# Start-up ordering of the shared projection bank in the slot-pipelined phase one of a hand-synchronised two-layer graph block

A Trainium2 kernel in raw Bass, reviewed for correctness before it was run.

## The reference

~~~python
import numpy as np
import jax
import jax.numpy as jnp
def _softmax(x, axis=-1):
    return jax.nn.softmax(x, axis=axis)
def _gelu(x):
    return jax.nn.gelu(x, approximate=True)
def _silu(x):
    return jax.nn.silu(x)
def _sigmoid(x):
    return jax.nn.sigmoid(x)
def _layernorm(x, axis=-1, eps=1e-05):
    m = jnp.mean(x, axis=axis, keepdims=True)
    v = jnp.var(x, axis=axis, keepdims=True)
    return (x - m) / jnp.sqrt(v + eps)
def _scatter_add(tgt, idx, src, axis=0):
    return tgt.at[idx].add(src)
def _segment_sum(src, seg, n):
    return jax.ops.segment_sum(src, seg, n)
kernel_name = 'mk_adj_resnorm_d2_adj_r2_051084'
def setup_inputs(seed: int=0):
    np.random.seed(seed)
    _w = jnp.asarray
    def _rec_inputs():
        import jax
        import jax.numpy as jnp
        _gk = jax.random.key(seed)
        x = 7.22e-05 + 1 * jax.random.normal(jax.random.fold_in(_gk, 1), (128, 128, 512), jnp.float32)
        _w = (1.0 + jnp.arange(128, dtype=jnp.float32)) ** (-0.5)
        _w = _w / _w.mean()
        _pij = jnp.clip(0.125 * _w[:, None] * _w[None, :], 0.0, 1.0)
        _a = jax.random.uniform(jax.random.fold_in(_gk, 2), (128, 128, 128)) < _pij
        _a = jnp.logical_or(_a, jnp.swapaxes(_a, -1, -2))
        _a = jnp.logical_or(_a, jnp.eye(128, dtype=bool))
        _af = _a.astype(jnp.float32)
        _af = _af * jax.random.uniform(jax.random.fold_in(_gk, 3), (128, 128, 128), jnp.float32, 0.05, 4.42607)
        adj = _af
        return (x, adj)
    x, adj = _rec_inputs()
    def _L0_gnn_setup():
        import jax, jax.numpy as jnp
        import numpy as np
        NUM_HEADS = 16
        key = jax.random.key(seed)
        ks = jax.random.split(key, 7)
        B, N, D = (16, 256, 512)
        return {'x': jax.random.normal(ks[0], (B, N, D), dtype=jnp.float32), 'spatial_encoding': jax.random.normal(ks[1], (B, N, N), dtype=jnp.float32), 'edge_encoding': jax.random.normal(ks[2], (B, N, N), dtype=jnp.float32), 'Wq': jax.random.normal(ks[3], (D, D), dtype=jnp.float32) * D ** (-0.5), 'Wk': jax.random.normal(ks[4], (D, D), dtype=jnp.float32) * D ** (-0.5), 'Wv': jax.random.normal(ks[5], (D, D), dtype=jnp.float32) * D ** (-0.5), 'Wo': jax.random.normal(ks[6], (D, D), dtype=jnp.float32) * D ** (-0.5)}
    _L0_gnn_all = _L0_gnn_setup()
    _L0_gnn_in = {k: v for k, v in _L0_gnn_all.items() if k in ('Wq', 'Wk', 'Wv', 'Wo')}
    del _L0_gnn_all
    def _L1_gnn_setup():
        import jax, jax.numpy as jnp
        import numpy as np
        B, N, H, E = (64, 256, 512, 4)
        BN_EPS = 1e-05
        key = jax.random.key(seed)
        ks = jax.random.split(key, 6)
        x = jax.random.normal(ks[0], (B, N, H), dtype=jnp.float32)
        adj = jax.random.uniform(ks[1], (B, N, N), dtype=jnp.float32)
        stdv = 1.0 / np.sqrt(H)
        expert_w = jax.random.uniform(ks[2], (E, H, H), minval=-stdv, maxval=stdv, dtype=jnp.float32)
        r_std = 1.0 / np.sqrt(H)
        router_w = jax.random.uniform(ks[3], (H, E), minval=-r_std, maxval=r_std, dtype=jnp.float32)
        router_b = jax.random.uniform(ks[4], (E,), minval=-r_std, maxval=r_std, dtype=jnp.float32)
        bn_gamma = jnp.ones((E, H), dtype=jnp.float32)
        bn_beta = jnp.zeros((E, H), dtype=jnp.float32)
        return {'x': x, 'adj': adj, 'router_w': router_w, 'router_b': router_b, 'expert_w': expert_w, 'bn_gamma': bn_gamma, 'bn_beta': bn_beta}
    _L1_gnn_all = _L1_gnn_setup()
    _L1_gnn_in = {k: v for k, v in _L1_gnn_all.items() if k in ('router_w', 'router_b', 'expert_w', 'bn_gamma', 'bn_beta')}
    del _L1_gnn_all
    return {'x': x, 'adj': adj, 'L0_gnn_Wq': _L0_gnn_in['Wq'], 'L0_gnn_Wk': _L0_gnn_in['Wk'], 'L0_gnn_Wv': _L0_gnn_in['Wv'], 'L0_gnn_Wo': _L0_gnn_in['Wo'], 'L1_gnn_router_w': _L1_gnn_in['router_w'], 'L1_gnn_router_b': _L1_gnn_in['router_b'], 'L1_gnn_expert_w': _L1_gnn_in['expert_w'], 'L1_gnn_bn_gamma': _L1_gnn_in['bn_gamma'], 'L1_gnn_bn_beta': _L1_gnn_in['bn_beta']}
def reference(x, adj, L0_gnn_Wq, L0_gnn_Wk, L0_gnn_Wv, L0_gnn_Wo, L1_gnn_router_w, L1_gnn_router_b, L1_gnn_expert_w, L1_gnn_bn_gamma, L1_gnn_bn_beta):
    import jax
    import jax.numpy as jnp
    def _L0_gnn_ref(x, spatial_encoding, edge_encoding, Wq, Wk, Wv, Wo):
        import jax, jax.numpy as jnp
        import numpy as np
        NUM_HEADS = 16
        B, N, D = x.shape
        H = NUM_HEADS
        hd = D // H
        scale = D ** (-0.5)
        def split_heads(t):
            return t.reshape(B, N, H, hd).transpose(0, 2, 1, 3)
        q = split_heads(x @ Wq.T)
        k = split_heads(x @ Wk.T)
        v = split_heads(x @ Wv.T)
        bias = (spatial_encoding + edge_encoding)[:, None]
        a = jnp.einsum('bhnd,bhmd->bhnm', q, k) * scale + bias
        row_nonzero = jnp.any(a != 0, axis=-1, keepdims=True)
        a = jnp.where(row_nonzero, a, -jnp.inf)
        p = jax.nn.softmax(a, axis=-1)
        p = jnp.where(jnp.isnan(p), 0.0, p)
        o = jnp.einsum('bhnm,bhmd->bhnd', p, v)
        o = o.transpose(0, 2, 1, 3).reshape(B, N, D)
        return o @ Wo.T
    def _L1_gnn_ref(x, adj, router_w, router_b, expert_w, bn_gamma, bn_beta):
        import jax, jax.numpy as jnp
        import numpy as np
        B, N, H, E = (64, 256, 512, 4)
        BN_EPS = 1e-05
        scores = x.mean(axis=1) @ router_w + router_b
        top1 = jnp.argmax(scores, axis=-1)
        n_exp = expert_w.shape[0]
        W = expert_w[top1]
        support = jnp.einsum('bnh,bhk->bnk', x, W)
        out = jnp.einsum('bnm,bmk->bnk', adj, support)
        s = jax.ops.segment_sum(out.sum(axis=1), top1, num_segments=n_exp)
        ss = jax.ops.segment_sum((out * out).sum(axis=1), top1, num_segments=n_exp)
        cnt = jax.ops.segment_sum(jnp.ones_like(top1, dtype=out.dtype), top1, num_segments=n_exp) * out.shape[1]
        cnt = jnp.maximum(cnt, 1.0)[:, None]
        mean = s / cnt
        var = ss / cnt - mean * mean
        m = mean[top1][:, None, :]
        inv = jax.lax.rsqrt(var[top1][:, None, :] + BN_EPS)
        y = (out - m) * inv * bn_gamma[top1][:, None, :] + bn_beta[top1][:, None, :]
        return jax.nn.relu(y)
    x = _layernorm(x + _L0_gnn_ref(x, adj, adj, L0_gnn_Wq, L0_gnn_Wk, L0_gnn_Wv, L0_gnn_Wo), axis=-1)
    x = _layernorm(x + _L1_gnn_ref(x, adj, L1_gnn_router_w, L1_gnn_router_b, L1_gnn_expert_w, L1_gnn_bn_gamma, L1_gnn_bn_beta), axis=-1)
    return x
_drawn_inputs = setup_inputs
def setup_inputs(seed=0):
    import zlib
    import numpy as np
    out = dict(_drawn_inputs(seed))
    spreads = {'L1_gnn_bn_gamma': (1.0, 0.2), 'L1_gnn_bn_beta': (0.0, 0.1)}
    factors = {}
    for name, (base, spread) in spreads.items():
        noise = np.random.default_rng([zlib.crc32(name.encode()), seed]).standard_normal(out[name].shape)
        drawn = base * np.exp(spread * noise) if base else spread * noise
        out[name] = jnp.asarray(drawn.astype(out[name].dtype))
    for name, factor in factors.items():
        out[name] = (out[name] * factor).astype(out[name].dtype)
    return out
~~~

## The kernel before

This version failed with a data race:

~~~text
PsumBankConflict: PSUM bank conflict (core 0): Activation READ(bank4) and the earlier PE WRITE(bank4) both use PSUM bank 4, partitions 0-31, and nothing orders them: the earlier instruction is PE instruction #30 and engine Activation is only synchronized with PE instructions through #12. Two engines may not access one 2048-byte PSUM bank within the same 32-partition quadrant at the same time, reads included and whether or not their bytes overlap (here partitions 0-127 on PE and 0-127 on Activation): the bank is one single-ported RAM per partition and the hardware does not arbitrate. On trn2 the NEFF runs to completion and NRT reports TRAINIUM_NC_ERROR_TYPE_PSUM_COLLISION (NRT_EXEC_COMPLETED_WITH_ERR, code 1004), a colliding read can return corrupted data and a colliding Activation or DVE write is mostly dropped; measured for every pairing of a PE write, an Activation read or write and a DVE read or write in one block, clean across quadrants and across banks. Order the two with a semaphore wait, or put them on different banks. (neuron-cc's scheduler fences such pairs, in a pass concourse does not run; Tile serializes the accesses to each PSUM bank.)
Prior Instruction I-2199 :  PE Matmult out=[dt.float32@bank4_set:[[512, 128], [1, 512]]] in=[dt.float32r@xT_hi_set+512:[[4096, 128], [1, 512]], dt.float32r@wq_lo_set+640:[[2048, 128], [1, 128]]] start_tensor_calc=False stop_tensor_calc=False tile_size=(128, 128) tile_position=(0, 0) 
[cut]
~~~

Parts that the change does not touch are left out, as marked.

~~~python
from contextlib import ExitStack
import concourse.bass as bass
from concourse import mybir
from concourse.alu_op_type import AluOpType as ALU
F32 = mybir.dt.float32
F32R = mybir.dt.float32r
I32 = mybir.dt.int32
ACT = mybir.ActivationFunctionType
AX = mybir.AxisListType
P = 128
HEADS = 16
EPS = 1e-5
def graph_block_program(nc, x, xT, adj, adjT, wqT, wkT, wvT, woT, router_w, router_b, expert_w,
                        gamma, beta, out):
    B, N, D = x.shape
    E = router_w.shape[2]
    C = D // P
    HPC = HEADS // C
    HD = D // HEADS
    HALF_SCALE = 0.5 * float(D) ** -0.5
    assert N == P and HD == 32 and C == 4 and B % 8 == 0 and B >= 32
    x1_dram = nc.dram_tensor("x1_scratch", (P, B, D), F32, kind="Internal").ap()
    expert_hi_dram = nc.dram_tensor("expert_hi_scratch", (E, P, C, D), F32, kind="Internal").ap()
    expert_lo_dram = nc.dram_tensor("expert_lo_scratch", (E, P, C, D), F32, kind="Internal").ap()
    conv_dram = nc.dram_tensor("conv_scratch", (P, B, D), F32, kind="Internal").ap()
    with ExitStack() as ctx:
        def sem(name):
            return ctx.enter_context(nc.semaphore(name))
        expert_of = ctx.enter_context(nc.sbuf_tensor("expert_of", [1, B], I32))
        moments = ctx.enter_context(nc.sbuf_tensor("moments", [P, E * 2 * D], F32))
        ident = ctx.enter_context(nc.sbuf_tensor("ident", [P, P], F32))
        constants = ctx.enter_context(nc.sbuf_tensor("constants", [P, 2], F32))
        ones, minus_half = constants[:, 0:1], constants[:, 1:2]
        bank = [ctx.enter_context(nc.psum_tensor(f"bank{i}", [P, 512], F32)) for i in range(8)]
# ... lines 35 to 37 left out
        def sb(name, shape, dt=F32):
            return p1.enter_context(nc.sbuf_tensor(name, shape, dt))
# ... lines 40 to 99 left out
        conv_done = sem("conv_done")
        qk_copied = sem("qk_copied")
        v_copied = sem("v_copied")
        probT_copied = sem("probT_copied")
# ... lines 104 to 134 left out
        SLOT_LOOP_START, SLOT_LOOP_END, SLOT_END = 8, B - 16, B + 5
# ... lines 136 to 154 left out
            return (u + k) % m
        Y = P + 1
        READY = 4 + E
        phase_one = ExitStack()
        block = phase_one.enter_context(nc.Block())
        @block.sync
        def _(sp):
            def load_xT(pair):
                wait(sp, x_split, pair)
                sp.dma_start(xT_in[:, :, :], xT[:, bass.ds(pair, 1), :].rearrange(
                    "p g (c n) -> p (g c) n", c=C)).then_inc(ld_xT, 16)
            for i, (k, w) in enumerate(zip("vqko", (wvT, wqT, wkT, woT))):
                if i == 1:
                    load_xT(0)
                    sp.dma_start(conv[:, :, :].rearrange("p k d -> p (k d)"), xT[:, 1, :]).then_inc(ld_xT1, 16)
                if i >= 2:
                    sp.wait_ge(w_split, i - 1)
                sp.dma_start(prob[:, i % 2, :, :].rearrange("p h m -> p (h m)"),
                             w).then_inc(ld_w[i], 16)
            for dst, src in ((rw[:, :, :], router_w), (rb[:, :], router_b.unsqueeze(0))):
                sp.dma_start(dst, src).then_inc(ld_const, 16)
            def slot(i, u, side, live):
                t = i * 4 + u
                b = t - 3
                if live(b):
                    wait(sp, x1_ready, b + 1)
                    par = pv_mod(u, -3, 2)
                    sp.dma_start(x1_dram[:, bass.ds(b, 1), :].rearrange("p b d -> p (b d)"),
                                 x1[:, par, :]).then_inc(st_x1[par], 16)
                b = t - 5
                if live(b):
                    wait(sp, conv_copied, b + 1)
                    sp.dma_start(conv_dram[:, bass.ds(b, 1), :].rearrange("p b d -> p (b d)"),
                                 conv[:, 0, :]).then_inc(st_conv, 16)
                b = t + 1
                if live(b):
                    par = (u + 1) % 2
                    wait(sp, biased, HPC * (b - 1))
                    sp.dma_start(adj_in[:, par, :], adj[bass.ds(b, 1), :, :].rearrange(
                        "b n m -> n (b m)")).then_inc(ld_adj[par], 16)
                b = t - 2
                if live(b):
                    par = u % 2
                    wait(sp, y_done, b - 1)
                    sp.dma_start(adjT_in[:, par, 0:P], adjT[:, bass.ds(b, 1), :].rearrange(
                        "m b n -> m (b n)")).then_inc(ld_adjT[par], 16)
                b = t - 4
                if live(b):
                    wait(sp, expert_known, b + 1)
                    e = sp.value_load(expert_of[0:1, bass.ds(b, 1)], min_val=0, max_val=E - 1)
                    if isinstance(b, int) and b == 0:
                        sp.wait_ge(st_expert, 32 * E)
                    wait(sp, conv_done, b)
                    sp.dma_start(expert_hi[:, :, :].bitcast(F32), expert_hi_dram[bass.ds(e, 1), :, :, :].rearrange(
                        "e p c d -> p (e c) d")).then_inc(ld_hi, 16)
                    sp.dma_start(expert_lo[:, :, :].bitcast(F32), expert_lo_dram[bass.ds(e, 1), :, :, :].rearrange(
                        "e p c d -> p (e c) d")).then_inc(ld_lo, 16)
                b = t - 1
                if live(b):
                    wait(sp, residual_added, b)
                    sp.dma_start(x_in[:, :], x[bass.ds(b, 1), :, :].rearrange(
                        "b n d -> n (b d)")).then_inc(ld_x, 16)
                if u >= 2:
                    pair = i * 2 + u + 3
                    if live(2 * pair):
                        load_xT(pair)
                if isinstance(t, int) and -2 <= t <= E - 2:
                    e = t + 2
                    if e >= 1:
                        sp.wait_ge(expert_split, e)
                        sp.dma_start(expert_hi_dram[e - 1, :, :, :],
                                     expert_hi[:, :, :].bitcast(F32)).then_inc(st_expert, 16)
                        sp.dma_start(expert_lo_dram[e - 1, :, :, :],
                                     expert_lo[:, :, :].bitcast(F32)).then_inc(st_expert, 16)
                    if e < E:
                        sp.dma_start(moments[:, 0:C * D], expert_w[:, e * C * D:(e + 1) * C * D]
                                     ).then_inc(ld_expert, 16)
            run_slots(sp, slot, -4)
            for par in range(2):
                sp.wait_ge(st_x1[par], 16 * (B // 2))
            sp.wait_ge(st_conv, 16 * B)
        @block.gpsimd
        def _(pool):
            pool.memset(ident[:, :], 0.0).then_inc(pool_zeroed, 1)
            pool.memset(adjT_in[:, :, P:P + 1], 1.0 / N).then_inc(pool_ready, 1)
            pool.memset(ones[:, :], 1.0).then_inc(pool_ready, 1)
            pool.memset(minus_half[:, :], -0.5).then_inc(pool_ready, 1)
            for e in range(E):
                pool.memset(rank[:, e:e + 1], float(E - e)).then_inc(pool_ready, 1)
            pool.wait_ge(pool_zeroed, 1)
            pool.affine_select(out=ident[:, :], in_=ident[:, :], compare_op=ALU.not_equal, fill=1.0,
                               base=0, pattern=[[-1, P]], channel_multiplier=1).then_inc(pool_ready, 1)
            pool.wait_ge(pool_ready, READY - 1)
            def split_xT(pair, par, at, staged):
                if isinstance(pair, int) and pair == 1:
                    pool.wait_ge(ld_xT1, 16)
                else:
                    wait(pool, ld_xT, 16 * (pair if not isinstance(pair, int) or pair else 1))
                if at == 0:
                    wait(pool, v_done, 2 * pair - 4)
                    wait(pool, qk_done, 4 * pair - 8)
                pool.sem_inc(pool_passed)
                part = slice(2 * P * at, 2 * P * at + 2 * P)
                pool.tensor_copy(xT_hi[:, par, :, part], staged).then_inc(x_rounded, 1)
                wait(pool, x_rounded, pair + 1)
                pool.tensor_tensor(xT_lo[:, par, :, part], staged,
                                   xT_hi[:, par, :, part].bitcast(F32), ALU.subtract).then_inc(x_split, 1)
            split_xT(0, 0, 0, xT_in[:, :, :])
            split_xT(1, 0, 1, conv[:, :, :].rearrange("p k (c n) -> p (k c) n", c=C // 2))
            def slot(i, u, side, live):
                t = i * 4 + u
                b = t - 5
                if live(b):
                    if isinstance(b, int) and b == 0:
                        pool.wait_ge(moments_cleared, 1)
                    wait(pool, squared, b + 1)
                    e = pool.value_load(expert_of[0:1, bass.ds(b, 1)], min_val=0, max_val=E - 1)
                    wait(pool, moments_added, b)
                    acc = moments[:, bass.ds(e * 2 * D, 2 * D)]
                    pool.tensor_tensor(acc, acc, conv[:, :, :].rearrange("p k d -> p (k d)"),
                                       ALU.add).then_inc(moments_added, 1)
                if u >= 2:
                    pair = i * 2 + u + 2
                    if live(2 * pair) and (not isinstance(t, int) or pair >= 2):
                        split_xT(pair, side, u - 2, xT_in[:, :, :])
                if live(t - 2):
                    wait(pool, var_ready, t - 1)
                    pool.tensor_tensor(rstd[:, :], var_eps[:, :], minus_half[:, 0:1],
                                       ALU.pow).then_inc(rstd_made, 1)
            run_slots(pool, slot, -4)
        @block.tensor
        def _(pe):
            def mm(dst, lhsT, rhs, start, stop):
                return pe.matmul(dst, lhsT, rhs, start=start, stop=stop)
            def mm3(dst, lhs, rhs):
                n = len(lhs)
                for i, ((lh, ll), (rh, rl)) in enumerate(zip(lhs, rhs)):
                    mm(dst, lh, rh, i == 0, False)
                    mm(dst, lh, rl, False, False)
                    last = mm(dst, ll, rh, False, i == n - 1)
                return last
            pe.wait_ge(pool_ready, READY)
            pe.wait_ge(w_split, 3)
            def slot(i, u, side, live):
                t = i * 4 + u
                quad_live = live(4 * (i + 1)) if isinstance(t, int) else True
                def scores():
                    if not live(t):
                        return
                    wait(pe, qk_copied, 2 * C * (i + 1))
                    wait(pe, biased, HPC * t)
                    wait(pe, probT_copied, C * (t - 1))
                    for c in range(C):
                        for h in range(HPC):
                            rows = slice(HD * h, HD * h + HD)
                            last = mm(ps_heads[h][:, c * P:(c + 1) * P], graph_units(side, u, rows, c, 0),
                                      graph_units(side, u, rows, c, 1), True, True)
                    last.then_inc(scores_done, 1)
                def project(k, c, dst):
                    if not quad_live:
                        return
                    wait(pe, x_split, 2 * (i + 2))
                    nxt = (side + 1) % 2
                    mm3(dst[:, :],
                        [(w_hi[k][:, j, c * P:(c + 1) * P], w_lo[k][:, j, c * P:(c + 1) * P]) for j in range(C)],
                        [(xT_hi[:, nxt, j, :], xT_lo[:, nxt, j, :]) for j in range(C)]).then_inc(qk_done, 1)
                def turn(c):
                    b = t - 1
                    if not live(b):
                        return
                    if c == 0:
                        wait(pe, normalised, b + 1)
                        if live(t):
                            wait(pe, biased, HPC * (t + 1))
                        wait(pe, probT_copied, C * b)
                    for h in range(HPC):
                        last = pe.transpose(ps_heads[c][:, h * P:(h + 1) * P],
                                            prob[:, pv_mod(u, -1, 2), HPC * c + h, :], ident[:, :])
                    last.then_inc(turned, 1)
                def times_v(c):
                    b = t - 1
                    if not live(b):
                        return
                    if c == 0:
                        wait(pe, v_copied, b + 1)
                        wait(pe, y_split, b - 1)
                    wait(pe, probT_copied, C * b + c + 1)
                    for h in range(HPC):
                        col = (HPC * c + h) * HD
                        last = mm(ps_c[HD * h:HD * h + HD, c * P:(c + 1) * P],
                                  v[:, pv_mod(u, -1, 4), col:col + HD], probT[:, HPC * c + h, :], True, True)
                    if c == C - 1:
                        last.then_inc(pv_done, 1)
                scores()
                copied = 2 * C * (i + 1) + 2 * u
                if quad_live:
                    if live(t - 5):
                        wait(pe, squared, t - 4)
                    else:
                        wait(pe, v_copied, t + 2)
                project("q", u, ps_a)
                if quad_live:
                    if live(t - 3):
                        wait(pe, residual_added, t - 2)
                    else:
                        wait(pe, qk_copied, copied)
                project("k", u, ps_b)
                b = t + 2
                if live(b):
                    xpar, at = (side + (u + 2) // 4) % 2, (u + 2) % 4 * P
                    if quad_live:
                        wait(pe, qk_copied, copied + 1)
                    else:
                        wait(pe, squared, t - 4)
                    mm3(ps_a[:, :],
                        [(xT_hi[:, xpar, j, at:at + P], xT_lo[:, xpar, j, at:at + P])
                         for j in range(C)],
                        [(w_hi["v"][:, j, :], w_lo["v"][:, j, :]) for j in range(C)]).then_inc(v_done, 1)
                turn(0)
                turn(1)
                turn(2)
                turn(3)
                b = t - 3
                if live(b):
                    p4 = pv_mod(u, -3, 4)
                    wait(pe, x1_ready, b + 1)
                    wait(pe, ld_adjT[p4 % 2], 16 * (half(i, u, -3) + 1))
                    if live(t - 2):
                        wait(pe, oT_split, t - 1)
                    else:
                        wait(pe, y_split, b)
                    wait(pe, expert_known, b)
                    for c in range(C):
                        lhsT = x1[:, p4 % 2, c * P:(c + 1) * P]
                        dst = ps_c[:, c * Y:(c + 1) * Y] if c < C - 1 else ps_small[:, 0:Y]
                        last = mm(dst, lhsT, adjT_in[:, p4 % 2, :], True, True)
                    last.then_inc(y_done, 1)
                b = t - 2
                if live(b):
                    wait(pe, oT_split, b + 1)
                    if isinstance(b, int) and b == 0:
                        pe.wait_ge(w_split, 4)
                    if quad_live:
                        wait(pe, qk_copied, copied + 2)
                    else:
                        wait(pe, residual_added, b)
                    mm3(ps_b[:, :], [(oT_hi[:, j, :], oT_lo[:, j, :]) for j in range(C)],
                        [(w_hi["o"][:, j, :], w_lo["o"][:, j, :]) for j in range(C)]).then_inc(proj_done, 1)
                b, y2 = t - 4, u % 2
                if live(b):
                    if live(t + 2):
                        wait(pe, v_copied, t + 3)
                    else:
                        wait(pe, squared, b)
                    wait(pe, ld_hi, (b + 1) * 16)
                    for c in range(C):
                        mm(ps_a[:, :], yT_hi[:, y2, c, :], expert_hi[:, c, :], c == 0, False)
                        mm(ps_a[:, :], yT_lo[:, y2, c, :], expert_hi[:, c, :], False, False)
                    wait(pe, ld_lo, (b + 1) * 16)
                    for c in range(C):
                        last = mm(ps_a[:, :], yT_hi[:, y2, c, :], expert_lo[:, c, :], False, c == C - 1)
                    last.then_inc(conv_done, 1)
                b = t - 3
                if live(b):
                    if isinstance(b, int) and b == 0:
                        pe.wait_ge(ld_const, 32)
                    wait(pe, y_split, b + 1)
                    for c in range(C):
                        last = mm(ps_small[0:1, P + 2:P + 2 + E], sums[:, c:c + 1],
                                  rw[:, c, :], c == 0, c == C - 1)
                    last.then_inc(router_done, 1)
                for c in range(C):
                    times_v(c)
            run_slots(pe, slot, -4)
        @block.scalar
        def _(act):
            def slot(i, u, side, live):
                t = i * 4 + u
                quad_live = live(4 * (i + 1)) if isinstance(t, int) else True
                def copy_projected(k, c, src):
                    if quad_live:
                        wait(act, qk_done, 2 * C * (i + 1) + 2 * c + k + 1)
                        wait(act, scores_done, t + 1)
                        act.activation(units((side + 1) % 2, c, k), src[:, :].rearrange("p (g n) -> p g n", g=4),
                                       ACT.Copy).then_inc(qk_copied, 1)
                def copy_turned(c):
                    if live(t - 1):
                        wait(act, turned, C * (t - 1) + c + 1)
                        wait(act, pv_done, t - 1)
                        act.activation(probT[:, HPC * c:HPC * (c + 1), :].rearrange("p h n -> p (h n)"),
                                       ps_heads[c][:, :], ACT.Copy).then_inc(probT_copied, 1)
                def exps(b, par2, h0, h1):
                    if live(b):
                        for h in range(h0, h1):
                            last = act.activation(prob[:, par2, h, :], prob[:, par2, h, :], ACT.Exp,
                                                  bias=neg_max2[:, par2, h:h + 1], scale=2.0,
                                                  accum_out=row_sum[:, par2, h:h + 1])
                        if h1 == HEADS:
                            last.then_inc(exp_done, 1)
                b = t - 2
                if live(b):
                    wait(act, pv_done, b + 1)
                    wait(act, proj_done, b)
                    act.activation(oT_hi[:, :, :].rearrange("p c n -> p (c n)"), ps_c[:, :],
                                   ACT.Copy).then_inc(oT_rounded, 1)
                exps(t - 1, pv_mod(u, -1, 2), HEADS // 2, HEADS)
                copy_projected(0, u, ps_a)
                copy_projected(1, u, ps_b)
                if live(t + 2):
                    wait(act, v_done, t + 3)
                    wait(act, pv_done, t - 1)
                    act.activation(v[:, pv_mod(u, 2, 4), :], ps_a[:, :], ACT.Copy).then_inc(v_copied, 1)
                for c in range(C):
                    copy_turned(c)
                b = t - 3
                if live(b):
                    y2 = pv_mod(u, -3, 2)
                    wait(act, y_done, b + 1)
                    wait(act, conv_done, b - 1)
                    act.activation(yT_hi[:, y2, 0:C - 1, :], ps_c[:, 0:(C - 1) * Y].rearrange(
                        "p (c n) -> p c n", c=C - 1)[:, :, 0:P], ACT.Copy)
                    act.activation(yT_hi[:, y2, C - 1, :], ps_small[:, 0:P], ACT.Copy).then_inc(y_rounded, 1)
                if live(t):
                    wait(act, abs_found, t + 1)
                    wait(act, max_doubled, t + 1)
                exps(t, u % 2, 0, HEADS // 2)
                b = t - 4
                if live(b):
                    wait(act, conv_done, b + 1)
                    if isinstance(t, int) and b == 0:
                        act.wait_ge(x_split, 2)
                    wait(act, st_conv, 16 * b)
                    wait(act, moments_added, b)
                    act.activation(conv[:, 0, :], ps_a[:, :], ACT.Copy).then_inc(conv_copied, 1)
                    act.activation(conv[:, 1, :], ps_a[:, :], ACT.Square).then_inc(squared, 1)
            run_slots(act, slot, -4)
        @block.vector
        def _(dve):
            for i, k in enumerate("vqko"):
                dve.wait_ge(ld_w[i], 16)
                stage = prob[:, i % 2, :, :].rearrange("p h m -> p (h m)")
                hi = w_hi[k][:, :, :].rearrange("p c d -> p (c d)")
                dve.tensor_copy(hi, stage).then_inc(w_rounded, 1)
                dve.wait_ge(w_rounded, i + 1)
                dve.tensor_tensor(w_lo[k][:, :, :].rearrange("p c d -> p (c d)"), stage,
                                  hi.bitcast(F32), ALU.subtract).then_inc(w_split, 1)
            dve.wait_ge(w_split, 4)
            dve.wait_ge(pool_ready, READY)
            dve.wait_ge(ld_const, 32)
            def split_expert(e):
                dve.wait_ge(ld_expert, 16 * (e + 1))
                if e:
                    dve.wait_ge(st_expert, 32 * e)
                hi = expert_hi[:, :, :].rearrange("p c d -> p (c d)")
                dve.tensor_copy(hi, moments[:, 0:C * D]).then_inc(expert_rounded, 1)
                dve.wait_ge(expert_rounded, e + 1)
                dve.tensor_tensor(expert_lo[:, :, :].rearrange("p c d -> p (c d)"), moments[:, 0:C * D],
                                  hi.bitcast(F32), ALU.subtract).then_inc(expert_split, 1)
                if e == E - 1:
                    dve.wait_ge(expert_split, E)
                    dve.memset(moments[:, :], 0.0).then_inc(moments_cleared, 1)
            def slot(i, u, side, live):
                t = i * 4 + u
                b = t - 2
                if live(b):
                    wait(dve, oT_rounded, b + 1)
                    wait(dve, proj_done, b)
                    dve.tensor_tensor(oT_lo[:, :, :].rearrange("p c n -> p (c n)"), ps_c[:, :],
                                      oT_hi[:, :, :].rearrange("p c n -> p (c n)").bitcast(F32),
                                      ALU.subtract).then_inc(oT_split, 1)
                if live(t):
                    wait(dve, scores_done, t + 1)
                    wait(dve, ld_adj[u % 2], 16 * (half(i, u) + 1))
                    wait(dve, turned, C * (t - 1))
                    for h in range(HPC):
                        dve.scalar_tensor_tensor(
                            out=prob[:, u % 2, h:HEADS:HPC, :],
                            in0=ps_heads[h][:, :].rearrange("p (c m) -> p c m", c=C),
                            scalar=HALF_SCALE,
                            in1=adj_in[:, u % 2, :].unsqueeze(1).to_broadcast([P, C, P]),
                            op0=ALU.mult, op1=ALU.add).then_inc(biased, 1)
                b = t - 1
                if live(b):
                    p2 = pv_mod(u, -1, 2)
                    wait(dve, exp_done, b + 1)
                    dve.reciprocal(inv_sum[:, :], row_sum[:, p2, :]).then_inc(sum_inverted, 1)
                    wait(dve, sum_inverted, b + 1)
                    dve.scalar_tensor_tensor(out=inv_sum[:, :], in0=abs_max[:, p2, :], scalar=0.0,
                                             in1=inv_sum[:, :], op0=ALU.not_equal,
                                             op1=ALU.mult).then_inc(zero_rows_out, 1)
                    wait(dve, zero_rows_out, b + 1)
                    dve.tensor_tensor(prob[:, p2, :, :], prob[:, p2, :, :],
                                      inv_sum[:, :].unsqueeze(2).to_broadcast([P, HEADS, P]),
                                      ALU.mult).then_inc(normalised, 1)
                if live(t):
                    wait(dve, biased, HPC * (t + 1))
                    dve.tensor_reduce(neg_max2[:, u % 2, :], prob[:, u % 2, :, :], AX.X, ALU.max,
                                      negate=True).then_inc(max_found, 1)
                    wait(dve, max_found, t + 1)
                    dve.tensor_scalar(neg_max2[:, u % 2, :], neg_max2[:, u % 2, :], 2.0, None,
                                      ALU.mult).then_inc(max_doubled, 1)
# ... lines 556 to 614 left out
def phase_two(nc, ctx, v):
# ... lines 616 to 621 left out
    G = 4
    NG = B // G
    RING = 8 if NG % 8 == 0 and NG > 8 else 4
    STORE_LAG = RING // 2
    JOIN_LAG, FINAL_LAG = 2, 8
    ACT_GRAPHS = 3
    assert NG % RING == 0 and NG > RING and G == 4
    def sb(name, shape, dt=F32):
        return ctx.enter_context(nc.sbuf_tensor(name, shape, dt))
    def sem(name):
        return ctx.enter_context(nc.semaphore(name))
# ... lines 633 to 856 left out
def kernel(x, adj, L0_gnn_Wq, L0_gnn_Wk, L0_gnn_Wv, L0_gnn_Wo, L1_gnn_router_w, L1_gnn_router_b,
# ... lines 858 to 862 left out
    B, N, D = x.shape
    E = L1_gnn_bn_gamma.shape[0]
    C = D // P
# ... lines 866 to 883 left out
    ins = [nc.dram_tensor(k, a.shape, F32, kind="ExternalInput").ap() for k, a in arrays.items()]
    out = nc.dram_tensor("out", (B, N, D), F32, kind="ExternalOutput").ap()
# ... lines 886 to 889 left out
~~~

## The change

Phase one runs five engines through a common sequence of slots, with the query, key and value projections and the expert convolution sharing two PSUM banks. The change makes the tensor engine wait, in the slots before the convolution is live, until the scalar engine has copied the previous slot's query projection out of `ps_a`. From slot 5 on, the existing wait on `squared` covers the same bank. The aim is to remove the bank 4 conflict reported at start-up without slowing the steady loop.

~~~diff
--- before.py
+++ after.py
@@ -351,8 +351,9 @@
                     if live(t - 5):
                         wait(pe, squared, t - 4)
                     else:
                         wait(pe, v_copied, t + 2)
+                        wait(pe, qk_copied, copied - 1)
                 project("q", u, ps_a)
                 if quad_live:
                     if live(t - 3):
                         wait(pe, residual_added, t - 2)
~~~

## The check

The check is the build for the chip, then a run in the instruction-level simulator with its race detector on. The run must end, and the outputs must be finite and agree with the reference within bounds. The ways it can end:

A. it passes
B. a data race: two accesses to the same memory (SBUF, PSUM or DRAM) that nothing orders, a PSUM bank conflict among them
C. a semaphore race: a wait that different increments can meet, or an increment or clear that is not ordered with a wait and can change what the wait sees
D. deadlock or hang: instructions wait on each other for ever, whether the build finds the cycle, the simulator stops, or the run times out
E. NaN or inf turns up in an output or on the way
F. wrong values: finite, but they differ from the reference by more than the check allows
G. a read of memory that was never written or still holds another tile's data, or an access out of bounds
H. the build refuses the kernel: no space, an operand or instruction that the hardware rules do not allow, or a check of the builder such as low-precision accumulation
I. the chip stops the program with an error

## The review, before the run

**The changed wait.** `qk_copied` rises only on the scalar engine, twice per slot: q, then k. On entry to slot t the finished slots have contributed `copied = 2*C*(i+1)+2*u`, so the previous q copy is increment `copied - 1`.
- Slot -4: the value is -1. The `wait` helper is not shown, but it already receives negatives such as `v_copied, t + 2` = -2.
- Slot -3: the value is 1, so matmuls #25 to #36 wait for the first q copy. This orders the reported pair.
- Slot -2: the value is 3. Slot -1: 5, with `v_copied` 1.
- Slots 0 to 4: already implied by `v_copied, t + 2`, because that copy comes later in scalar order.
- In slots -3 to -1 the awaited copy, with everything before it on the scalar engine, needs only `qk_done` from earlier slots, and in slots 0 to 4 the wait is already implied, so the wait adds no cycle.

**PSUM, by bank and quadrant (the Trainium skill, "PSUM — Partial Sum Buffer").**
- `ps_a`: v waits for `qk_copied, copied + 1`. Convolution waits for `v_copied, t + 3`. The next q waits for `squared, t - 4`. Safe, drain slots included.
- `ps_b`: k waits for `copied` or `residual_added, t - 2`. The output projection waits for `copied + 2`. Safe.
- `ps_heads`: scores wait for `biased, HPC * t` and `probT_copied, C * (t - 1)`. Turns wait for `biased, HPC * (t + 1)`. Safe. Each row tile has its own bank.
- `ps_c`, `ps_small`: `oT_split`, `y_split` and `expert_known` separate the uses, as far as the shown lines tell.

**Other areas.** Weight staging through `prob` is guarded by `w_split, i - 1`. `conv` as staging for pair 1 is guarded by `x_split, 2` on the scalar engine. No shape, dtype or numeric path changes. The new semaphore wait has one incrementing engine.

**The xT supply at start-up, counted.** The old run stopped at PE #30, so little beyond that point had been exercised.
- The sync prologue loads pair 0 with `load_xT(0)` (`ld_xT` = 16) and pair 1 into `conv` on `ld_xT1`.
- Slots load `pair = i * 2 + u + 3` for `u >= 2`. With `run_slots(sp, slot, -4)` the first quad is i = -1, which gives pairs 3 and 4. Pair 2 belongs to i = -2, u = 3, which is slot -5.
- Pool splits `pair = i * 2 + u + 2`, so pair 2 falls at slot -2, after a wait for `ld_xT >= 32`.
- Sync at slot -2 calls `load_xT(3)`, which first waits for `x_split >= 3`.
- `x_split` is 2 after pairs 0 and 1. Its third increment needs Pool to pass `ld_xT >= 32`, but only 16 has arrived.

Sync therefore waits for Pool, and Pool waits for a DMA that sync never issues. The tensor engine finishes slots -4 to -1 on `x_split` 2. In slot 0 it runs `scores()`, then stops at `wait(pe, x_split, 2 * (i + 2))` = 4. Sync never reaches the first adjacency load in slot -1 or the first expert load later in slot -2, so nothing can free the ring.

No other shown block issues an xT load. Pool's guard `pair >= 2` has no effect with a start of -4 but is needed with a start of -5, where Pool's pair would be 1. That suggests the schedule was laid out for an earlier first slot.

The escape is the unseen body of `run_slots`: if it also visits slot -5, pair 2 is loaded and the counts `16 * pair` fit exactly. Read plainly, the argument -4 is the first slot.

**Least trusted place:** the sync engine's `pair = i * 2 + u + 3` against the first slot -4.

Chances: A 27%, B 7%, C 2%, D 58%, E 1%, F 3%, G 1%, H 1%, I 0%.

Forecast: D

## The result

The version deadlocked.

~~~text
DeadlockException: Deadlock detected!
simulate(): machine quiescent with 31 timeline(s) still parked — deadlock:
  core 0 I-1263: parked on SemWait { wait: SyncWait { sync_type: semaphore, id: 110, ant_name: Some("ld_xT"), wait_mode: sem_ge_imm, wait_value: Some(32), wait_reg: None }, receive_overhead_ns: 8 }
  core 0 I-2324: parked on DeviceAcquire { device: Engine { engine: PE, component: WAIT_STAGE }, role: OTHER, parts: DeviceParts { mask: 65535, mode: 0 } }
  core 0 I-2324: parked on SemWait { wait: SyncWait { sync_type: semaphore, id: 123, ant_name: Some("x_split"), wait_mode: sem_ge_imm, wait_value: Some(4), wait_reg: None }, receive_overhead_ns: 29 }
  core 0 I-2325: parked on DeviceAcquire { device: Engine { engine: PE, component: WAIT_STAGE }, role: OTHER, parts: DeviceParts { mask: 65535, mode: 0 } }
  core 0 I-2326: parked on DeviceAcquire { device: Engine { engine: PE, component: WAIT_STAGE }, role: OTHER, parts: DeviceParts { mask: 65535, mode: 0 } }
  core 0 I-2327: parked on DeviceAcquire { device: Engine { engine: PE, component: WAIT_STAGE }, role: OTHER, parts: DeviceParts { mask: 65535, mode: 0 } }
  core 0 I-2328: parked on DeviceAcquire { device: Engine { engine: PE, component: WAIT_STAGE }, role: OTHER, parts: DeviceParts { mask: 65535, mode: 0 } }
  core 0 I-2329: parked on DeviceAcquire { device: Engine { engine: PE, component: WAIT_STAGE }, role: OTHER, parts: DeviceParts { mask: 65535, mode: 0 } }
  core 0 I-2330: parked on DeviceAcquire { device: Engine { engine: PE, component: WAIT_STAGE }, role: OTHER, parts: DeviceParts { mask: 65535, mode: 0 } }
  core 0 I-2331: parked on DeviceAcquire { device: Engine { engine: PE, component: WAIT_STAGE }, role: OTHER, parts: DeviceParts { mask: 65535, mode: 0 } }
  core 0 I-63: parked on SemWait { wait: SyncWait { sync_type: semaphore, id: 123, ant_name: Some("x_split"), wait_mode: sem_ge_imm, wait_value: Some(3), wait_reg: None }, receive_overhead_ns: 0 }
  core 0 I-6991: parked on SemWait { wait: SyncWait { sync_type: semaphore, id: 128, ant_name: Some("qk_done"), wait_mode: sem_ge_imm, wait_value: Some(9), wait_reg: None }, receive_overhead_ns: 4 }
  core 0 I-8793: parked on SemWait { wait: SyncWait { sync_type: 
~~~

## The repair

A later version passed the same check. Against the failing version:

~~~diff
--- before.py
+++ after.py
@@ -208,18 +208,20 @@
                     sp.dma_start(expert_hi[:, :, :].bitcast(F32), expert_hi_dram[bass.ds(e, 1), :, :, :].rearrange(
                         "e p c d -> p (e c) d")).then_inc(ld_hi, 16)
                     sp.dma_start(expert_lo[:, :, :].bitcast(F32), expert_lo_dram[bass.ds(e, 1), :, :, :].rearrange(
                         "e p c d -> p (e c) d")).then_inc(ld_lo, 16)
                 b = t - 1
                 if live(b):
                     wait(sp, residual_added, b)
                     sp.dma_start(x_in[:, :], x[bass.ds(b, 1), :, :].rearrange(
                         "b n d -> n (b d)")).then_inc(ld_x, 16)
+                if isinstance(t, int) and t == -4:
+                    load_xT(2)
                 if u >= 2:
                     pair = i * 2 + u + 3
                     if live(2 * pair):
                         load_xT(pair)
                 if isinstance(t, int) and -2 <= t <= E - 2:
                     e = t + 2
                     if e >= 1:
                         sp.wait_ge(expert_split, e)
                         sp.dma_start(expert_hi_dram[e - 1, :, :, :],
~~~

## Why

**The fault.** No line on the sync engine loads the third xT pair, pair 2. The prologue issues `load_xT(0)` on `ld_xT` and loads pair 1 into `conv` on `ld_xT1`. Inside the slots, sync loads `pair = i * 2 + u + 3` for `u >= 2`, starting from `run_slots(sp, slot, -4)`. Slot -4 is i = -1, u = 0. The first loads are therefore at slot -2 (u = 2, pair 3) and slot -1 (u = 3, pair 4). Pair 2 would need i = -2, u = 3, which is slot -5.

**Code order.**
- Sync: prologue, then `load_xT(3)` at slot -2. Its first line is `wait(sp, x_split, pair)`, that is `x_split` at least 3. The DMA that raises `ld_xT` stands after that wait.
- Pool: `split_xT(0, ...)` and `split_xT(1, ...)` bring `x_split` to 2. At slot -2, `pair = i * 2 + u + 2` is 2. `split_xT` first waits for `ld_xT` at `16 * pair` = 32. The subtract that makes `x_split` 3 stands after that wait.

`ld_xT` holds 16, from pair 0 alone. Pool waits for a second load that only sync can issue. Sync waits for a third split that only Pool can make. Each one's increment lies behind its own wait.

**Match with the tool.**
- I-1263 waits for `ld_xT` at 32, which is Pool with pair 2.
- I-63 waits for `x_split` at 3, which is sync with pair 3.
- I-2324 waits for `x_split` at 4. This is the tensor engine's `2 * (i + 2)` with i = 0, first met in slot 0.
- I-6991 waits for `qk_done` at 9. This is the scalar engine's `2 * C * (i + 1) + 2 * c + k + 1` with i = c = k = 0.
- I-2325 to I-2331 are parked for the tensor engine's wait stage, which fits instructions queued behind I-2324.

**The change under review.** The added `wait(pe, qk_copied, copied - 1)` does not cause the hang. It aims at the earlier conflict, whose instruction can be counted out: matmuls #25 to #36 are slot -3's q projection. The reported operand `wq_lo_set+640` is j = 1, c = 1, the sixth of those twelve, so #30. This run passed that place and stopped in slot 0 without the report, which fits the wait having done its work. The xT supply lines are the same in both versions.

**The repair.** `if isinstance(t, int) and t == -4:` with `load_xT(2)` adds the missing producer. That load waits for `x_split` at 2, which Pool's two opening splits meet from prologue loads. `ld_xT` then reaches 32, Pool splits pair 2 and `x_split` reaches 3. `load_xT(3)` follows, Pool splits pair 3 at slot -1, and the tensor engine gets its 4. From there, loads and splits match pair by pair. This is a cure, and both added lines belong to it.

Lowering a wait instead would not be one. If sync skipped its wait, the DMA of pair 3 would raise `ld_xT` to 32 and Pool would split it as pair 2 (not run).

**Not settled.** The output is cut at I-8793, so the remaining parked timelines are unknown. The vector engine could be held by `ld_expert` or `ld_adj`, both loaded by sync after the stuck line. The evidence does not settle whether the schedule once began at slot -5.

## On a chip

A chip would hang as well: sync and Pool each hold a semaphore wait whose increment lies behind the other's wait, and nothing in the code breaks the ring. The Trainium skill, "Debugging Trainium Hangs", names an unsatisfiable set of semaphore waits as a kernel-level cause of hangs, and the execute would end in a timeout. This rests on the code and that page; no chip run is shown.

## The review in hindsight

The review forecast D and named the cause. The step that decided it was listing the pairs that sync really issues, instead of trusting that loads and splits run over the same range: "Pair 2 belongs to i = -2, u = 3, which is slot -5." It then set the counts against each other: 16 arrived against 32 wanted, and 2 splits against 3.

It also placed the tensor engine's stop at `wait(pe, x_split, 2 * (i + 2))` = 4 in slot 0, which the tool shows.

Looking past the changed line helped. The review noted that the earlier run had stopped at PE #30, so later start-up traffic was largely unexercised.

Its open escape, that `run_slots` might also visit slot -5, is closed by the run. With pair 2 loaded, Pool would not be parked at 32. The remark that the schedule was laid out for an earlier first slot remains a guess. No real flaw stands out.

## What to carry to other kernels

When a software pipeline has a hand-written prologue, list by index what the prologue and the first slots produce, and list what the consumer takes. The two lists must join without a gap. Here the code's loads go 0, 1, 3, 4 and its splits go 0, 1, 2, 3.

A run that stops early at a race says little about the waits after that point. After mending the race, count the increments of every start-up semaphore through the first steady slot.
